# A change to a kernel

A Trainium2 kernel in Tile for eight cores. Each change is traced through the code before it is run; then its result is given, and at the end why.

## The inputs

From the reference program:

~~~python
kernel_name = 'mk_vit_tower_d1_tok_img1024_r4_b50127'
~~~

The reference program's inputs, by name, type and shape, before any split over the cores:

~~~text
x: bfloat16 [64, 3, 96, 96]
L0_tok_W: bfloat16 [256, 768]
L0_tok_b: bfloat16 [256]
L0_tok_class_token: bfloat16 [1, 1, 256]
L0_tok_pos_embedding: bfloat16 [1, 37, 256]
L0_attn_Wq: bfloat16 [256, 256]
L0_attn_bq: bfloat16 [256]
L0_attn_Wk: bfloat16 [256, 256]
L0_attn_bk: bfloat16 [256]
L0_attn_Wv: bfloat16 [256, 256]
L0_attn_bv: bfloat16 [256]
L0_attn_Wo: bfloat16 [256, 256]
L0_attn_bo: bfloat16 [256]
L0_attn_R: bfloat16 [16, 16]
L0_ffn_rms_w: bfloat16 [256]
L0_ffn_gate_w: bfloat16 [8, 256]
L0_ffn_W1: bfloat16 [8, 256, 1024]
L0_ffn_b1: bfloat16 [8, 1024]
L0_ffn_W2: bfloat16 [8, 1024, 256]
L0_ffn_b2: bfloat16 [8, 256]
~~~

## The kernel

This version passes the check below.

~~~python
import numpy as np
import ml_dtypes
import concourse.bass as bass
from concourse import mybir
from concourse.libnrt import ArmIdentity, get_dma_mask_from_physical
F32 = mybir.dt.float32
FR = mybir.dt.float32r
BF = mybir.dt.bfloat16
F16 = mybir.dt.float16
I32 = mybir.dt.int32
ALU = mybir.AluOpType
ACT = mybir.ActivationFunctionType
AX = mybir.AxisListType
ENG = mybir.EngineType
PSUM = bass.MemoryType.PSUM
NB = 8
S = 38
T = NB * S
GR = [(0, 3), (3, 3), (6, 2)]
E = 8
CAP = 296
def input_shard_spec():
    return {"x": (("core_a", "core_b", "hbm"), None, None, None)}
def _consts():
    bf = ml_dtypes.bfloat16
    i = np.arange(128)
    c1 = np.eye(128, dtype=np.float32).astype(bf)
    c = np.zeros((128, 4 * 128), np.float32)
    c[:, 0:128] = (i[:, None] // 16) == (i[None, :] // 16)
    c[:, 128:256] = i[:, None] < i[None, :]
    for t in range(114):
        n = t % S
        if n < 37:
            c[n, 256 + t] = 1
            c[37, 256 + t] = n > 0
            c[38, 256 + t] = n == 0
    c[0:16, 384:512] = np.arange(16)[:, None] == (i[None, :] % 16)
    f = np.zeros((128, 168), np.float32)
    for t in range(114):
        f[t, t // S] = (t % S) < 37
        f[t, 3] = (t % S) < 37
    f[:, 4] = 1e-5
    f[:, 5] = 1e-11
    f[:, 6] = 1e-8
    f[:, 7] = i
    f[:, 8] = i + 128
    f[:, 9] = i + 256
    for g, (_, nb) in enumerate(GR):
        f[:, 10 + g] = np.where((i < nb * S) & (i % S < 37), -1e20, 1e20)
    f[:, 16:144] = np.eye(128)
    f[:, 144:168] = np.arange(24) % 8 != 0
    iota = np.broadcast_to(np.arange(CAP, dtype=np.float16), (128, CAP)).copy()
    return c1, c.astype(bf), f, iota
def kernel(tc, ins, outs):
    nc = tc.nc
    out = outs[0]
    c1_d, c2_d, cf_d, io_d = _consts()
    c1_d = nc.inline_tensor(c1_d, name="c1_c")
    c2_d = nc.inline_tensor(c2_d, name="c2_c")
    cf_d = nc.inline_tensor(cf_d, name="cf_c")
    io_d = nc.inline_tensor(io_d, name="io_c")
    V, A, P, G = nc.vector, nc.scalar, nc.tensor, nc.gpsimd
    SP = nc.sync
    from contextlib import ExitStack
    st = ExitStack()
    with st:
        sb = st.enter_context(tc.tile_pool(name="sb", bufs=1))
        wk = st.enter_context(tc.tile_pool(name="wk", bufs=3))
        x = ins["x"]
        xsb = [sb.tile([72, 16 * 96], BF, name=f"x{g}", tag="x3", bufs=6) for g in range(2)]
        wt_sb = sb.tile([128, 2, 768], BF, name="wt_sb", tag="x3", bufs=6)
        wa = {n: sb.tile([128, 2, 256], BF, name=f"w{n}_sb") for n in "qkvo"}
        idt = sb.tile([128, 128], BF, name="idt")
        c2 = sb.tile([128, 512], BF, name="c2")
        cf = sb.tile([128, 168], F32, name="cf")
        iota = sb.tile([128, CAP], F16, name="iota")
        p39 = sb.tile([39, 256], BF, name="p39")
        b6 = sb.tile([6, 128], BF, name="b6")
        rms8 = sb.tile([8, 256], BF, name="rms8")
        r16 = sb.tile([16, 16], BF, name="r16")
        rows = sb.tile([1, 2, 256], BF, name="rows")
        gw = sb.tile([8, 256], BF, name="gw")
        b2 = sb.tile([8, 256], BF, name="b2")
        b1 = sb.tile([128, 1024], BF, name="b1")
        w1 = [sb.tile([128, 2, 1024], BF, name=f"w1_{e}") for e in range(E)]
        w2 = [sb.tile([128, 8, 256], BF, name=f"w2_{e}") for e in range(E)]
        def ldx(g):
            SP.dma_start(out=xsb[g][:], in_=x[4 * g:4 * g + 4].rearrange("b c (gh ph) w -> (b c gh) (ph w)", ph=16))
        def ldw(eng, n):
            eng.dma_start(out=wa[n][:], in_=ins[f"L0_attn_W{n}"][:, :].rearrange("(t p) k -> p t k", p=128))
        A.dma_start(out=idt[:], in_=c1_d[:, :])
        ldx(0)
        ldx(1)
        A.dma_start(out=wt_sb[:], in_=ins["L0_tok_W"][:, :].rearrange("(t p) k -> p t k", p=128))
        A.preload_act_table_set("natural_log_exp_and_others")
        SP.dma_start(out=c2[:], in_=c2_d[:, :])
        ldw(SP, "k")
        SP.dma_start(out=p39[0:37, :], in_=ins["L0_tok_pos_embedding"][0])
        ldw(SP, "q")
        SP.dma_start(out=cf[:], in_=cf_d[:, :])
        ldw(SP, "v")
        ldw(SP, "o")
        wz = sb.tile([128, 256], BF, name="wz")
        V.memset(wz[:], 0.0)
        G.dma_start(out=p39[37:38, :], in_=ins["L0_tok_b"][:].unsqueeze(0))
        G.dma_start(out=p39[38:39, :], in_=ins["L0_tok_class_token"][0])
        G.dma_start(out=b6[0:2, :], in_=ins["L0_attn_bq"][:].rearrange("(t p) -> t p", p=128))
        G.dma_start(out=b6[2:4, :], in_=ins["L0_attn_bk"][:].rearrange("(t p) -> t p", p=128))
        G.dma_start(out=r16[:], in_=ins["L0_attn_R"][:, :])
        G.dma_start(out=b6[4:6, :], in_=ins["L0_ffn_rms_w"][:].rearrange("(t p) -> t p", p=128))
        pt = sb.tile([128, 2, 3, T], BF, name="pt")
        ptz = pt[:].rearrange("p h c (b s) -> p (h c b) s", s=S)
        V.memset(ptz[:, :, 0:1], 0.0)
        V.memset(ptz[:, :, 37:38], 0.0)
        ones = sb.tile([128, 128], BF, name="ones")
        V.memset(ones[:], 1.0)
        onesf = sb.tile([128, 8], F32, name="onesf")
        V.memset(onesf[:], 1.0)
        G.dma_start(out=rows[:, 0, :], in_=ins["L0_attn_bv"][:].unsqueeze(0))
        G.dma_start(out=rows[:, 1, :], in_=ins["L0_attn_bo"][:].unsqueeze(0))
        G.dma_start(out=gw[:], in_=ins["L0_ffn_gate_w"][:, :])
        G.dma_start(out=rms8[:], in_=ins["L0_ffn_rms_w"][:].unsqueeze(0).to_broadcast([8, 256]))
        G.dma_start(out=iota[:], in_=io_d[:, :])
        G.dma_start(out=b2[:], in_=ins["L0_ffn_b2"][:, :])
        G.memset(b1[:], 0.0)
        G.dma_start(out=b1[0:8, :], in_=ins["L0_ffn_b1"][:, :])
        for e in range(E):
            SP.dma_start(out=w1[e][:], in_=ins["L0_ffn_W1"][e].rearrange("(t p) f -> p t f", p=128))
            SP.dma_start(out=w2[e][:], in_=ins["L0_ffn_W2"][e].rearrange("(t p) d -> p t d", p=128))
        idb = idt[:]
        blk = c2[:, 0:128]
        tri = c2[:, 128:256]
        e39 = c2[0:39, 256:384]
        rep = c2[0:16, 384:512]
        idf = cf[:, 16:144]
        bdn = sb.tile([128, 128], FR, name="bdn")
        bd1 = sb.tile([128, 128], FR, name="bd1")
        idr = sb.tile([128, 128], FR, name="idr")
        xh = sb.tile([128, 3, 256], BF, name="xh")
        G.tensor_scalar(bdn[:], blk, -1.0 / 32.0, None, op0=ALU.mult)
        G.tensor_copy(bd1[:], blk)
        G.memset(xh[96:128, 0:2, :], 0.0)
        G.memset(xh[64:128, 2, :], 0.0)
        G.tensor_copy(idr[:], idf)
        gc = sb.tile([8, 256], F32, name="gc")
        gm = sb.tile([8, 1], F32, name="gm")
        G.tensor_tensor(gc[:], gw[:], rms8[:], op=ALU.mult)
        V.tensor_reduce(gm[:], gc[:], axis=AX.X, op=ALU.add)
        G.tensor_scalar(gm[:], gm[:], 1.0 / 256, None, op0=ALU.mult)
        G.tensor_scalar(gc[:], gc[:], gm[:, 0:1], None, op0=ALU.subtract)
        h2 = sb.tile([128, 3, 256], F32, name="h2")
        G.memset(h2[96:128, 0:2, :], 0.0)
        G.memset(h2[64:128, 2, :], 0.0)
        psF = st.enter_context(tc.tile_pool(name="psF", bufs=1, space=PSUM))
        psA_cm = tc.tile_pool(name="psA", bufs=4, space=PSUM)
        psA = psA_cm.__enter__()
        def bank(shape, dt=F32):
            return psA.tile(shape, dt, tag="b", name="bank")
        hp0 = psF.tile([128, 256], F32, tag="f0", name="hp0")
        hp1 = psF.tile([128, 256], F32, tag="f1", name="hp1")
        hp2 = psF.tile([128, 256], F32, tag="f3", name="hp2")
        fill = psF.tile([128, 256], F32, tag="f2", name="fill")
        hps = [hp0[:], hp1[:], hp2[:]]
        def warm(n):
            for _ in range(n):
                P.matmul(fill[:], wz[:, 0:128], wz[:], start=True, stop=True)
        warm(12)
        wtT = sb.tile([128, 6, 256], BF, name="wtT", tag="x3", bufs=6)
        def xpose(g):
            xp = sb.tile([72, 6, 16, 16], BF, name=f"xp{g}", tag="x3", bufs=6)
            xv = xsb[g][:].rearrange("p (ph gw pw) -> p gw ph pw", ph=16, gw=6)
            V.tensor_copy(xp[:, 0:4], xv[:, 0:4])
            A.copy(xp[:, 4:6], xv[:, 4:6])
            for hh in range(2):
                tp = bank([128, 6, 72], BF)
                for gwi in range(6):
                    P.transpose(tp[:, gwi, :], xp[:, gwi, hh * 8:(hh + 1) * 8, :].rearrange("p a b -> p (a b)"), idb[0:72, 0:72])
                src = tp[:].rearrange("p gw (b c gh) -> p c b gh gw", b=4, c=3)
                dst = pt[:, hh].rearrange("p c (b s) -> p c b s", s=S)[:, :, 4 * g:4 * g + 4, 1:37].rearrange(
                    "p c b (gh gw) -> p c b gh gw", gh=6)
                for c in range(3):
                    if (c + hh) % 2 == 0:
                        V.tensor_copy(dst[:, c], src[:, c])
                    else:
                        A.copy(dst[:, c], src[:, c])
        def wpose(h):
            tp = bank([128, 3, 256], BF)
            for k in range(3):
                for t in range(2):
                    P.transpose(tp[:, k, t * 128:(t + 1) * 128], wt_sb[:, t, (h * 3 + k) * 128:(h * 3 + k + 1) * 128], idb)
            if h == 0:
                V.tensor_copy(wtT[:, h * 3:h * 3 + 3, :], tp[:])
            else:
                A.copy(wtT[:, h * 3:h * 3 + 3, :], tp[:])
        xpose(0)
        xpose(1)
        wpose(0)
        wpose(1)
        wT = {}
        def apose(n, eng):
            wT[n] = sb.tile([128, 2, 256], FR, name=f"wT{n}")
            tp = bank([128, 2, 256], BF)
            for k in range(2):
                for t in range(2):
                    P.transpose(tp[:, k, t * 128:(t + 1) * 128], wa[n][:, t, k * 128:(k + 1) * 128], idb)
            if eng is A:
                A.copy(wT[n][:], tp[:])
            else:
                V.tensor_copy(wT[n][:], tp[:])
        apose("k", A)
        apose("q", V)
        apose("v", A)
        apose("o", A)
        xlT = sb.tile([128, 2, T], FR, name="xlT")
        for g, (b0, nb) in enumerate(GR):
            m, t0 = nb * S, b0 * S
            hp = hps[g]
            P.matmul(hp[0:m, :], e39[:, 0:m], p39[:], start=True, stop=False)
            for hh in range(2):
                for c in range(3):
                    P.matmul(hp[0:m, :], pt[:, hh, c, t0:t0 + m], wtT[:, c * 2 + hh, :], start=False, stop=(hh == 1 and c == 2))
        xls = []
        mvs = []
        for g, (b0, nb) in enumerate(GR):
            m = nb * S
            s6 = wk.tile([128, 6], F32, name="l16")
            mv = wk.tile([128, 2], F32, name="l1mv")
            V.bn_stats(s6[0:m, :], hps[g][0:m, :])
            V.bn_aggr(mv[0:m, :], s6[0:m, :])
            mvs.append(mv)
            rs = wk.tile([128, 1], F32, name="rs")
            A.activation(rs[0:m], mv[0:m, 1:2], ACT.Ln, bias=cf[0:m, 4:5])
            A.activation(rs[0:m], rs[0:m], ACT.Exp, scale=-0.5)
            xl = wk.tile([128, 256], F32, name="xl")
            V.tensor_scalar(xl[0:m, :], hps[g][0:m, :], mv[0:m, 0:1], rs[0:m, 0:1], op0=ALU.subtract, op1=ALU.mult)
            xls.append(xl)
            if g == 0:
                mp = bank([128, 6], BF)
                P.transpose(mp[:], b6[:], idb[0:6, 0:6])
                bqk = sb.tile([128, 6], F32, name="bqk")
                V.tensor_copy(bqk[:], mp[:])
                rp = bank([128, 128])
                P.matmul(rp[:].rearrange("p (h d) -> p h d", h=8), rep, r16[:].unsqueeze(1).to_broadcast([16, 8, 16]), start=True, stop=True)
                bdr = sb.tile([128, 128], FR, name="bdr")
                V.scalar_tensor_tensor(bdr[:], rp[:], 0.25, blk, op0=ALU.mult, op1=ALU.mult)
        for g, (b0, nb) in enumerate(GR):
            m, t0 = nb * S, b0 * S
            tp = bank([128, 2, 128])
            for k in range(2):
                P.transpose(tp[:, k, 0:m], xls[g][0:m, k * 128:(k + 1) * 128], idf[0:m, 0:m])
            if g == 1:
                V.tensor_copy(xlT[:, :, t0:t0 + m], tp[:, :, 0:m])
            else:
                A.copy(xlT[:, :, t0:t0 + m], tp[:, :, 0:m])
        qk = {}
        def proj(n, bi):
            raw = sb.tile([128, 2, T], FR, name=f"{n}T", tag="q", bufs=4)
            sq = sb.tile([128, 2, T], FR, name=f"{n}sq", tag="q", bufs=4)
            for o in range(2):
                pq = bank([128, T])
                for k in range(2):
                    P.matmul(pq[:], wT[n][:, k, o * 128:(o + 1) * 128], xlT[:, k, :], start=(k == 0), stop=(k == 1))
                A.activation(sq[:, o, :], pq[:], ACT.Square, bias=bqk[:, bi + o:bi + o + 1])
                V.tensor_scalar(raw[:, o, :], pq[:], bqk[:, bi + o:bi + o + 1], None, op0=ALU.add)
            qk[n] = (raw, sq)
        kp = sb.tile([128, 3, 256], FR, name="kp")
        vs = sb.tile([128, 3, 256], F32, name="vs")
        vx = sb.tile([128, 3, 4, 256], FR, name="vx", tag="v12")
        qp = sb.tile([128, 2, T], FR, name="qp")
        zb = sb.tile([128, 2, T], F32, name="zb")
        proj("k", 2)
        for g, (b0, nb) in enumerate(GR):
            m, t0 = nb * S, b0 * S
            vv = bank([128, 256])
            P.matmul(vv[0:m, :], ones[0:1, 0:m], rows[:, 0, :], start=True, stop=False)
            for k in range(2):
                P.matmul(vv[0:m, :], xlT[:, k, t0:t0 + m], wT["v"][:, k, :], start=False, stop=(k == 1))
            A.copy(vs[0:m, g, :], vv[0:m, :])
            for b in range(nb):
                (G if (g, b) in ((0, 2), (1, 2)) else V).tensor_scalar(vx[0:m, g, b, :], vs[0:m, g, :], cf[0:m, b:b + 1], None, op0=ALU.mult)
        proj("q", 0)
        for g, (b0, nb) in enumerate(GR):
            m, t0 = nb * S, b0 * S
            kk = bank([128, 256])
            for o in range(2):
                P.matmul(kk[0:m, o * 128:(o + 1) * 128], qk["k"][0][:, o, t0:t0 + m], bdr[:], start=True, stop=False)
                P.matmul(kk[0:m, o * 128:(o + 1) * 128], qk["k"][1][:, o, t0:t0 + m], bdn[:], start=False, stop=True)
            A.activation(kp[0:m, g, :], kk[0:m, :], ACT.Exp)
        for o in range(2):
            pq = bank([128, T])
            P.matmul(pq[:], bdr[:], qk["q"][0][:, o, :], start=True, stop=False)
            P.matmul(pq[:], bdn[:], qk["q"][1][:, o, :], start=False, stop=True)
            A.activation(qp[:, o, :], pq[:], ACT.Exp)
        oT = sb.tile([128, 2, T], FR, name="oT")
        kvb = sb.tile([128, 2, NB, 128], FR, name="kvb", tag="t8", bufs=2)
        pks = {}
        for g, (b0, nb) in enumerate(GR):
            m = nb * S
            for o in range(2):
                pk = bank([128, nb, 128])
                P.matmul(pk[:], kp[0:m, g, o * 128:(o + 1) * 128], vx[0:m, g, 0:nb, o * 128:(o + 1) * 128], start=True, stop=True)
                V.tensor_tensor(kvb[:, o, b0:b0 + nb, :], pk[:], blk.unsqueeze(1).to_broadcast([128, nb, 128]), op=ALU.mult)
            if g == 0:
                for o in range(2):
                    pd = bank([128, T])
                    P.matmul(pd[:], bd1[:], qp[:, o, :], start=True, stop=True)
                    A.activation(zb[:, o, :], pd[:], ACT.Ln, bias=cf[:, 6:7])
                    A.activation(zb[:, o, :], zb[:, o, :], ACT.Exp, scale=-1.0)
            if g == 1:
                gp = bank([128, 2, 8])
                for k in range(2):
                    P.transpose(gp[:, k, :], gc[:, k * 128:(k + 1) * 128], idf[0:8, 0:8])
                gT = sb.tile([128, 2, 8], F32, name="gT")
                A.copy(gT[:], gp[:])
        po = [bank([128, T]) for _ in range(2)]
        for g, (b0, nb) in enumerate(GR):
            m, t0 = nb * S, b0 * S
            for o in range(2):
                for b in range(b0, b0 + nb):
                    P.matmul(po[o][:, b * S:(b + 1) * S], kvb[:, o, b, :], qp[:, o, b * S:(b + 1) * S], start=True, stop=True)
                V.tensor_tensor(oT[:, o, t0:t0 + m], po[o][:, t0:t0 + m], zb[:, o, t0:t0 + m], op=ALU.mult)
        for g, (b0, nb) in enumerate(GR):
            m, t0 = nb * S, b0 * S
            P.matmul(hps[g][0:m, :], ones[0:1, 0:m], rows[:, 1, :], start=False, stop=False, skip_group_check=True)
            for o in range(2):
                P.matmul(hps[g][0:m, :], oT[:, o, t0:t0 + m], wT["o"][:, o, :], start=False, stop=(o == 1), skip_group_check=True)
        lg = bank([128, 3, 9])
        mx = sb.tile([128, 3], F32, name="mx")
        eq = sb.tile([128, 3, 8], F32, name="eq")
        ohb = sb.tile([128, 3, 8], BF, name="ohb")
        oh9 = sb.tile([128, 3, 9], BF, name="oh9")
        ohi, ohx = oh9[:, :, 1:9], oh9[:, :, 0:8]
        G.memset(oh9[:], 0.0)
        sc = sb.tile([128, 3], F32, name="sc")
        G.memset(sc[:], 0.0)
        P.matmul(lg[:, :, 8], idf, cf[:, 10:13], start=True, stop=True)
        for g, (b0, nb) in enumerate(GR):
            m = nb * S
            A.copy(h2[0:m, g, :], hps[g][0:m, :])
            tp = bank([128, 2, 128])
            for k in range(2):
                P.transpose(tp[:, k, :], h2[:, g, k * 128:(k + 1) * 128], idf)
            xT = wk.tile([128, 2, 128], F32, name="xT")
            A.copy(xT[:], tp[:])
            for k in range(2):
                P.matmul(lg[:, g, 0:8], xT[:, k, :], gT[:, k, :], start=(k == 0), stop=(k == 1))
        V.tensor_reduce(mx[:], lg[:], axis=AX.X, op=ALU.max)
        V.tensor_tensor(eq[:], lg[:, :, 0:8], mx[:].unsqueeze(2).to_broadcast([128, 3, 8]), op=ALU.is_ge)
        for g in range(3):
            V.tensor_tensor_scan(oh9[:, g, 1:9], onesf[:], eq[:, g, :], 0.0, op0=ALU.mult, op1=ALU.max)
        V.tensor_tensor(ohb[:], ohi, ohx, op=ALU.subtract)
        cnt = bank([128, 8])
        for g in range(3):
            P.matmul(cnt[:], ones[:], ohb[:, g, :], start=(g == 0), stop=(g == 2))
        cum = bank([128, 4, 8])
        for g in range(3):
            for g2 in range(3):
                P.matmul(cum[:, g, :], ones[:], ohi[:, g2, :] if g2 < g else ohx[:, g2, :], start=(g2 == 0), stop=False)
            P.matmul(cum[:, g, :], tri, ohb[:, g, :], start=False, stop=True)
        for g2 in range(3):
            P.matmul(cum[:, 3, :], ones[:], ohx[:, g2, :], start=(g2 == 0), stop=(g2 == 2))
        regs = sb.tile([128, 16], I32, name="regs")
        V.tensor_scalar(regs[:, 0:8], cnt[:], 1.0, None, op0=ALU.max)
        lt = sb.tile([128, 3, 8], F32, name="lt")
        slot = sb.tile([128, 3], F32, name="slot")
        V.tensor_tensor(lt[:], cum[:, 0:3, :], ohb[:], op=ALU.mult)
        V.tensor_reduce(slot[:], lt[:], axis=AX.X, op=ALU.add)
        sl = sb.tile([128, 3, CAP], BF, name="sl")
        for g in range(3):
            V.tensor_scalar(sl[:, g, :], iota[:], slot[:, g:g + 1], cf[:, 3:4], op0=ALU.is_equal, op1=ALU.mult)
        V.tensor_copy(regs[:, 8:16], cum[:, 3, :])
        for g, (b0, nb) in enumerate(GR):
            m = nb * S
            s6 = wk.tile([128, 6], F32, name="l26")
            mv = wk.tile([128, 2], F32, name="l2mv")
            V.bn_stats(s6[0:m, :], hps[g][0:m, :])
            V.bn_aggr(mv[0:m, :], s6[0:m, :])
            A.activation(sc[0:m, g:g + 1], mv[0:m, 1:2], ACT.Ln, bias=cf[0:m, 5:6], scale=1.0 + 1e-6)
            A.activation(sc[0:m, g:g + 1], sc[0:m, g:g + 1], ACT.Exp, scale=-0.5)
            if g == 0:
                V.tensor_scalar(xh[0:m, g, :], hps[g][0:m, :], mv[0:m, 0:1], sc[0:m, g:g + 1], op0=ALU.subtract, op1=ALU.mult)
            else:
                nms = wk.tile([128, 1], F32, name="nms")
                V.scalar_tensor_tensor(nms[0:m], mv[0:m, 0:1], -1.0, sc[0:m, g:g + 1], op0=ALU.mult, op1=ALU.mult)
                A.activation(xh[0:m, g, :], hps[g][0:m, :], ACT.Identity, scale=sc[0:m, g:g + 1], bias=nms[0:m, 0:1])
        ld = sb.tile([128, 3, 9], F32, name="ld")
        ex = sb.tile([128, 3, 9], F32, name="ex")
        V.tensor_tensor(ld[:], lg[:], mx[:].unsqueeze(2).to_broadcast([128, 3, 9]), op=ALU.subtract)
        for g in range(3):
            A.activation(ex[:, g, :], ld[:, g, :], ACT.Exp, scale=sc[:, g:g + 1])
        tc.keep_in_program_order(A.preload_act_table_set("silu_and_others"))
        den = sb.tile([128, 3], F32, name="den")
        score = sb.tile([128, 3], F32, name="score")
        V.tensor_reduce(den[:], ex[:], axis=AX.X, op=ALU.add)
        V.reciprocal(score[:], den[:])
        xst = sb.tile([128, 2, 2 * CAP], BF, name="xst")
        G.memset(xst[:, :, CAP:], 0.0)
        for k in range(2):
            px = psF.tile([128, CAP], F32, tag=f"f{k}", name=f"px{k}")
            for g in range(3):
                P.matmul(px[:], xh[:, g, k * 128:(k + 1) * 128], sl[:, g, :], start=(g == 0), stop=(g == 2))
            if k == 0:
                A.activation(xst[:, k, 0:CAP], px[:], ACT.Copy, scale=bqk[:, 4:5])
            else:
                V.tensor_scalar(xst[:, k, 0:CAP], px[:], bqk[:, 5:6], None, op0=ALU.mult)
        slr = sb.tile([128, 3], FR, name="slr")
        V.tensor_copy(slr[:], slot[:])
        slT = sb.tile([128, 3, T], BF, name="slT")
        ohT = sb.tile([8, T], BF, name="ohT")
        warm(80)
        tps = psF.tile([128, T], F32, tag="f2", name="tps")
        tpo = psF.tile([8, T], BF, tag="f1", name="tpo")
        for g, (b0, nb) in enumerate(GR):
            m, t0 = nb * S, b0 * S
            P.matmul(tps[:, t0:t0 + m], slr[0:m, g:g + 1].to_broadcast([m, 128]), idr[0:m, 0:m], start=True, stop=True)
            P.transpose(tpo[:, t0:t0 + m], ohb[0:m, g, :], idb[0:m, 0:m])
        psA_cm.__exit__(None, None, None)
        psB_cm = tc.tile_pool(name="psB", bufs=1, space=PSUM, reuse_waits="tile")
        psB = psB_cm.__enter__()
        hpt = [psB.tile([128, 2, 512], F32, name=f"hp{i}") for i in range(2)]
        yp = [psF.tile([128, 512], F32, tag="f3", name="yp0"), psF.tile([128, 512], F32, tag="f0", name="yp1")]
        for d in range(2):
            P.matmul(yp[d][:, 0:256], wz[:, 0:128], wz[:], start=True, stop=True)
            P.matmul(yp[d][:, 256:CAP], wz[:, 0:128], wz[:, 0:CAP - 256], start=True, stop=True)
        ys = sb.tile([128, 2, CAP * 2], BF, name="ys")
        _, stv = nc.values_load_multi_w_load_instructions(regs[0:1, 8:16], engines=[ENG.DVE], min_val=0, max_val=CAP,
                                                          skip_runtime_bounds_check_because="prefix sums of counts that add up to CAP")
        _, cnts = nc.values_load_multi_w_load_instructions(regs[0:1, 0:8], engines=[ENG.PE, ENG.Activation], min_val=1, max_val=CAP,
                                                           skip_runtime_bounds_check_because="counts of at most CAP tokens, clamped to 1 from below")
        shP = [P.shape_register(e) for e in range(E)]
        shB = [P.shape_register(E + e) for e in range(E)]
        shA = [A.shape_register(e) for e in range(E)]
        xs = [sb.tile([128, 2, CAP], BF, name=f"xs{e}", tag="x3" if e < 6 else "q", bufs=6 if e < 6 else 4) for e in range(E)]
        hs = [sb.tile([128, 8, 512], BF, name=f"hs{i}", tag="t8", bufs=2) for i in range(2)]
        def pick(e):
            V.tensor_copy(xs[e][:], xst[:, :, bass.ds(stv[e], CAP) if e else slice(0, CAP)])
        def up(e):
            P.move_shape([shP[e], shB[e]], [[(1, cnts[e])], [(0, cnts[e])]])
            A.move_shape([shA[e]], [[(1, cnts[e]), (512, 2)]])
            for jj in range(4):
                hp = hpt[jj % 2]
                for j2 in range(2):
                    j = jj * 2 + j2
                    o = hp[:, j2, 0:CAP].shape_from_register(shP[e])
                    P.matmul(o, b1[:, j * 128:(j + 1) * 128], idt[:, e:e + 1].to_broadcast([128, CAP]).shape_from_register(shB[e]), start=True, stop=False)
                    for k in range(2):
                        P.matmul(o, w1[e][:, k, j * 128:(j + 1) * 128], xs[e][:, k, :].shape_from_register(shP[e]), start=False, stop=(k == 1))
                A.activation(hs[e % 2][:, jj * 2:jj * 2 + 2, :].shape_from_register(shA[e]),
                             hp[:].shape_from_register(shA[e]), ACT.Silu)
        def down(e):
            for d in range(2):
                for j in range(8):
                    P.matmul(yp[d][:, 0:CAP].shape_from_register(shP[e]), w2[e][:, j, d * 128:(d + 1) * 128],
                             hs[e % 2][:, j, 0:CAP].shape_from_register(shP[e]), start=(j == 0), stop=(j == 7))
                V.tensor_copy(ys[:, d, bass.ds(stv[e], CAP) if e else slice(0, CAP)], yp[d][:, 0:CAP])
        for e in range(E):
            pick(e)
        for i in range(3):
            V.tensor_scalar(slT[:, i, :], tps[:], cf[:, 7 + i:8 + i], None, op0=ALU.is_equal)
        V.tensor_copy(ohT[:], tpo[:])
        up(0)
        for e in range(E):
            if e + 1 < E:
                up(e + 1)
            down(e)
        psB_cm.__exit__(None, None, None)
        psC = st.enter_context(tc.tile_pool(name="psC", bufs=2, space=PSUM, reuse_waits="tile"))
        KT = [(0, 128), (128, 128), (256, 40)]
        yt = sb.tile([128, 3, 256], BF, name="yt")
        for i, (k0, kn) in enumerate(KT):
            tp = psC.tile([128, 256], BF, tag="t", name="tpy")
            for d in range(2):
                P.transpose(tp[0:kn, d * 128:(d + 1) * 128], ys[:, d, k0:k0 + kn], idb)
            if i == 1:
                V.tensor_copy(yt[0:kn, i, :], tp[0:kn, :])
            else:
                A.copy(yt[0:kn, i, :], tp[0:kn, :])
        res = sb.tile([128, 3, 256], BF, name="res")
        G.memset(res[:], 0.0)
        for g, (b0, nb) in enumerate(GR):
            m, t0 = nb * S, b0 * S
            py = psC.tile([128, 256], F32, tag="p", name="py")
            P.matmul(py[0:m, :], ohT[:, t0:t0 + m], b2[:], start=True, stop=False)
            for i, (k0, kn) in enumerate(KT):
                P.matmul(py[0:m, :], slT[0:kn, i, t0:t0 + m], yt[0:kn, i, :], start=False, stop=(i == 2))
            V.scalar_tensor_tensor(res[0:m, g, :], py[0:m, :], score[0:m, g:g + 1], h2[0:m, g, :], op0=ALU.mult, op1=ALU.add)
        every = sb.tile([128, 3, 8, 256], BF, name="every", tag="v12")
        G.memset(every[:], 0.0)
        with tc.collective(replica_groups=[list(range(8))], shared_outs=[every[:]], sems=3) as cc:
            by_logical = {ArmIdentity(k, n=128).logical: ArmIdentity(k, n=128).pa for k in range(128)}
            for arm in tc.SwitchCoreId([ENG.Pool], n=128):
                r = arm.logical % 8
                base = arm.logical - r
                pas = [by_logical[base + i] for i in range(8)]
                for g in range(3):
                    cc.remote_dma(every[:, g, r, :], res[:, g, :], remote_sem=cc.sems[g], pid=pas[0].pnc, routing_id=pas[0].rid,
                                  dma_engine_mask=get_dma_mask_from_physical(arm.pa.phys, pas[0].phys))
                if r == 0:
                    total = sum(bin(get_dma_mask_from_physical(p.phys, pas[0].phys)).count("1") for p in pas)
                    for g in range(3):
                        cc.wait_inc(cc.sems[g], total, acquire=[every[:, g]])
        ov = out[:, :, :].rearrange("(r b) n d -> n r b d", r=8)
        for b in range(NB):
            g, bl = b // 3, b % 3
            (nc.sync if b % 2 else nc.scalar).dma_start(out=ov[:, :, b, :], in_=every[bl * S:bl * S + 37, g, :, :])
~~~

## The check

Each version is built for the chip and then run in the instruction-level simulator with its race detector on. The run must end, and the outputs must be finite and agree with the reference within bounds. A version can fail by a data race, a semaphore race, a deadlock, NaN or inf, wrong values, a read of memory that it has not written, or a refusal by the build. The simulator fills memory that was never written with NaN and refuses most reads of bytes that still belong to an earlier tile. Tile gives a tile its slot at its first write; tiles of one tag take their slots in the order in which the code first writes them, while other ready work may be reordered; a deadlock over slots is found when the kernel is built. The race detector takes semaphore waits and drains, with what follows from them, as order. Queue order serves between TensorE's matmuls and transposes, except in the row-tile case below; on another engine it does not order a compute instruction's write after an earlier compute instruction's read, whatever the distance. It also counts as data races, when nothing orders them, two engines on one PSUM bank and 32-partition quadrant, reads included; two matmuls from different row tiles of one tiling mode into one bank and quadrant; and two Pool instructions in which different Q7 cores both read or both write the same 16 partitions, the cores being counted from each operand's start partition. A wait on an engine's compute instruction covers its earlier compute instructions. Most reads of SBUF or PSUM bytes last written under another tensor's name are refused, padding included.

## Change 1, to the kernel above

~~~diff
--- before.py
+++ after.py
@@ -81,7 +81,7 @@
         rows = sb.tile([1, 2, 256], BF, name="rows")
         gw = sb.tile([8, 256], BF, name="gw")
         b2 = sb.tile([8, 256], BF, name="b2")
-        b1 = sb.tile([128, 1024], BF, name="b1")
+        b1 = sb.tile([8, 1024], BF, name="b1")
         w1 = [sb.tile([128, 2, 1024], BF, name=f"w1_{e}") for e in range(E)]
         w2 = [sb.tile([128, 8, 256], BF, name=f"w2_{e}") for e in range(E)]
         def ldx(g):
@@ -122,8 +122,7 @@
         G.dma_start(out=rms8[:], in_=ins["L0_ffn_rms_w"][:].unsqueeze(0).to_broadcast([8, 256]))
         G.dma_start(out=iota[:], in_=io_d[:, :])
         G.dma_start(out=b2[:], in_=ins["L0_ffn_b2"][:, :])
-        G.memset(b1[:], 0.0)
-        G.dma_start(out=b1[0:8, :], in_=ins["L0_ffn_b1"][:, :])
+        G.dma_start(out=b1[:], in_=ins["L0_ffn_b1"][:, :])
         for e in range(E):
             SP.dma_start(out=w1[e][:], in_=ins["L0_ffn_W1"][e].rearrange("(t p) f -> p t f", p=128))
             SP.dma_start(out=w2[e][:], in_=ins["L0_ffn_W2"][e].rearrange("(t p) d -> p t d", p=128))
@@ -161,16 +160,16 @@
         hp2 = psF.tile([128, 256], F32, tag="f3", name="hp2")
         fill = psF.tile([128, 256], F32, tag="f2", name="fill")
         hps = [hp0[:], hp1[:], hp2[:]]
-        def warm(n):
+        def warm(n, n_=256):
             for _ in range(n):
-                P.matmul(fill[:], wz[:, 0:128], wz[:], start=True, stop=True)
+                P.matmul(fill[:, 0:n_], wz[:, 0:128], wz[:, 0:n_], start=True, stop=True)
         warm(12)
         wtT = sb.tile([128, 6, 256], BF, name="wtT", tag="x3", bufs=6)
         def xpose(g):
             xp = sb.tile([72, 6, 16, 16], BF, name=f"xp{g}", tag="x3", bufs=6)
             xv = xsb[g][:].rearrange("p (ph gw pw) -> p gw ph pw", ph=16, gw=6)
-            V.tensor_copy(xp[:, 0:4], xv[:, 0:4])
-            A.copy(xp[:, 4:6], xv[:, 4:6])
+            V.tensor_copy(xp[:, 0:3], xv[:, 0:3])
+            V.tensor_copy(xp[:, 3:6], xv[:, 3:6])
             for hh in range(2):
                 tp = bank([128, 6, 72], BF)
                 for gwi in range(6):
@@ -179,7 +178,7 @@
                 dst = pt[:, hh].rearrange("p c (b s) -> p c b s", s=S)[:, :, 4 * g:4 * g + 4, 1:37].rearrange(
                     "p c b (gh gw) -> p c b gh gw", gh=6)
                 for c in range(3):
-                    if (c + hh) % 2 == 0:
+                    if c == 1:
                         V.tensor_copy(dst[:, c], src[:, c])
                     else:
                         A.copy(dst[:, c], src[:, c])
@@ -211,6 +210,16 @@
         apose("q", V)
         apose("v", A)
         apose("o", A)
+        mp = bank([128, 6], BF)
+        P.transpose(mp[:], b6[:], idb[0:6, 0:6])
+        bqk = sb.tile([128, 6], F32, name="bqk")
+        A.copy(bqk[:], mp[:])
+        rp = bank([128, 128])
+        P.matmul(rp[:].rearrange("p (h d) -> p h d", h=8), rep, r16[:].unsqueeze(1).to_broadcast([16, 8, 16]), start=True, stop=True)
+        rps = sb.tile([128, 128], F32, name="rps")
+        A.activation(rps[:], rp[:], ACT.Copy, scale=0.25)
+        bdr = sb.tile([128, 128], FR, name="bdr")
+        G.tensor_tensor(bdr[:], rps[:], blk, op=ALU.mult)
         xlT = sb.tile([128, 2, T], FR, name="xlT")
         for g, (b0, nb) in enumerate(GR):
             m, t0 = nb * S, b0 * S
@@ -234,15 +243,6 @@
             xl = wk.tile([128, 256], F32, name="xl")
             V.tensor_scalar(xl[0:m, :], hps[g][0:m, :], mv[0:m, 0:1], rs[0:m, 0:1], op0=ALU.subtract, op1=ALU.mult)
             xls.append(xl)
-            if g == 0:
-                mp = bank([128, 6], BF)
-                P.transpose(mp[:], b6[:], idb[0:6, 0:6])
-                bqk = sb.tile([128, 6], F32, name="bqk")
-                V.tensor_copy(bqk[:], mp[:])
-                rp = bank([128, 128])
-                P.matmul(rp[:].rearrange("p (h d) -> p h d", h=8), rep, r16[:].unsqueeze(1).to_broadcast([16, 8, 16]), start=True, stop=True)
-                bdr = sb.tile([128, 128], FR, name="bdr")
-                V.scalar_tensor_tensor(bdr[:], rp[:], 0.25, blk, op0=ALU.mult, op1=ALU.mult)
         for g, (b0, nb) in enumerate(GR):
             m, t0 = nb * S, b0 * S
             tp = bank([128, 2, 128])
@@ -310,15 +310,20 @@
                 gp = bank([128, 2, 8])
                 for k in range(2):
                     P.transpose(gp[:, k, :], gc[:, k * 128:(k + 1) * 128], idf[0:8, 0:8])
+                bp = bank([128, 8, 8], BF)
+                for j in range(8):
+                    P.transpose(bp[:, j, :], b1[:, j * 128:(j + 1) * 128], idb[0:8, 0:8])
+                b1T = sb.tile([128, 8, 8], F32, name="b1T")
+                A.copy(b1T[:], bp[:])
                 gT = sb.tile([128, 2, 8], F32, name="gT")
                 A.copy(gT[:], gp[:])
-        po = [bank([128, T]) for _ in range(2)]
-        for g, (b0, nb) in enumerate(GR):
-            m, t0 = nb * S, b0 * S
+        for g, (b0, nb) in enumerate(GR):
+            m, t0 = nb * S, b0 * S
+            po = bank([128, 2, 128])
             for o in range(2):
-                for b in range(b0, b0 + nb):
-                    P.matmul(po[o][:, b * S:(b + 1) * S], kvb[:, o, b, :], qp[:, o, b * S:(b + 1) * S], start=True, stop=True)
-                V.tensor_tensor(oT[:, o, t0:t0 + m], po[o][:, t0:t0 + m], zb[:, o, t0:t0 + m], op=ALU.mult)
+                for b in range(nb):
+                    P.matmul(po[:, o, b * S:(b + 1) * S], kvb[:, o, b0 + b, :], qp[:, o, (b0 + b) * S:(b0 + b + 1) * S], start=True, stop=True)
+            V.tensor_tensor(oT[:, :, t0:t0 + m], po[:, :, 0:m], zb[:, :, t0:t0 + m], op=ALU.mult)
         for g, (b0, nb) in enumerate(GR):
             m, t0 = nb * S, b0 * S
             P.matmul(hps[g][0:m, :], ones[0:1, 0:m], rows[:, 1, :], start=False, stop=False, skip_group_check=True)
@@ -361,6 +366,8 @@
             P.matmul(cum[:, 3, :], ones[:], ohx[:, g2, :], start=(g2 == 0), stop=(g2 == 2))
         regs = sb.tile([128, 16], I32, name="regs")
         V.tensor_scalar(regs[:, 0:8], cnt[:], 1.0, None, op0=ALU.max)
+        _, cnts = nc.values_load_multi_w_load_instructions(regs[0:1, 0:8], engines=[ENG.PE, ENG.Activation], min_val=1, max_val=CAP,
+                                                           skip_runtime_bounds_check_because="counts of at most CAP tokens, clamped to 1 from below")
         lt = sb.tile([128, 3, 8], F32, name="lt")
         slot = sb.tile([128, 3], F32, name="slot")
         V.tensor_tensor(lt[:], cum[:, 0:3, :], ohb[:], op=ALU.mult)
@@ -369,6 +376,8 @@
         for g in range(3):
             V.tensor_scalar(sl[:, g, :], iota[:], slot[:, g:g + 1], cf[:, 3:4], op0=ALU.is_equal, op1=ALU.mult)
         V.tensor_copy(regs[:, 8:16], cum[:, 3, :])
+        _, stv = nc.values_load_multi_w_load_instructions(regs[0:1, 8:16], engines=[ENG.DVE], min_val=0, max_val=CAP,
+                                                          skip_runtime_bounds_check_because="prefix sums of counts that add up to CAP")
         for g, (b0, nb) in enumerate(GR):
             m = nb * S
             s6 = wk.tile([128, 6], F32, name="l26")
@@ -396,7 +405,7 @@
         xst = sb.tile([128, 2, 2 * CAP], BF, name="xst")
         G.memset(xst[:, :, CAP:], 0.0)
         for k in range(2):
-            px = psF.tile([128, CAP], F32, tag=f"f{k}", name=f"px{k}")
+            px = psF.tile([128, CAP], F32, tag="f3" if k else "f0", name=f"px{k}")
             for g in range(3):
                 P.matmul(px[:], xh[:, g, k * 128:(k + 1) * 128], sl[:, g, :], start=(g == 0), stop=(g == 2))
             if k == 0:
@@ -407,7 +416,7 @@
         V.tensor_copy(slr[:], slot[:])
         slT = sb.tile([128, 3, T], BF, name="slT")
         ohT = sb.tile([8, T], BF, name="ohT")
-        warm(80)
+        warm(60, 128)
         tps = psF.tile([128, T], F32, tag="f2", name="tps")
         tpo = psF.tile([8, T], BF, tag="f1", name="tpo")
         for g, (b0, nb) in enumerate(GR):
@@ -417,36 +426,27 @@
         psA_cm.__exit__(None, None, None)
         psB_cm = tc.tile_pool(name="psB", bufs=1, space=PSUM, reuse_waits="tile")
         psB = psB_cm.__enter__()
-        hpt = [psB.tile([128, 2, 512], F32, name=f"hp{i}") for i in range(2)]
+        hpt = [psB.tile([128, 512], F32, name=f"hpt{i}") for i in range(4)]
         yp = [psF.tile([128, 512], F32, tag="f3", name="yp0"), psF.tile([128, 512], F32, tag="f0", name="yp1")]
         for d in range(2):
-            P.matmul(yp[d][:, 0:256], wz[:, 0:128], wz[:], start=True, stop=True)
-            P.matmul(yp[d][:, 256:CAP], wz[:, 0:128], wz[:, 0:CAP - 256], start=True, stop=True)
+            V.memset(yp[d][:, 0:CAP], 0.0)
         ys = sb.tile([128, 2, CAP * 2], BF, name="ys")
-        _, stv = nc.values_load_multi_w_load_instructions(regs[0:1, 8:16], engines=[ENG.DVE], min_val=0, max_val=CAP,
-                                                          skip_runtime_bounds_check_because="prefix sums of counts that add up to CAP")
-        _, cnts = nc.values_load_multi_w_load_instructions(regs[0:1, 0:8], engines=[ENG.PE, ENG.Activation], min_val=1, max_val=CAP,
-                                                           skip_runtime_bounds_check_because="counts of at most CAP tokens, clamped to 1 from below")
         shP = [P.shape_register(e) for e in range(E)]
-        shB = [P.shape_register(E + e) for e in range(E)]
         shA = [A.shape_register(e) for e in range(E)]
         xs = [sb.tile([128, 2, CAP], BF, name=f"xs{e}", tag="x3" if e < 6 else "q", bufs=6 if e < 6 else 4) for e in range(E)]
         hs = [sb.tile([128, 8, 512], BF, name=f"hs{i}", tag="t8", bufs=2) for i in range(2)]
         def pick(e):
             V.tensor_copy(xs[e][:], xst[:, :, bass.ds(stv[e], CAP) if e else slice(0, CAP)])
         def up(e):
-            P.move_shape([shP[e], shB[e]], [[(1, cnts[e])], [(0, cnts[e])]])
-            A.move_shape([shA[e]], [[(1, cnts[e]), (512, 2)]])
-            for jj in range(4):
-                hp = hpt[jj % 2]
-                for j2 in range(2):
-                    j = jj * 2 + j2
-                    o = hp[:, j2, 0:CAP].shape_from_register(shP[e])
-                    P.matmul(o, b1[:, j * 128:(j + 1) * 128], idt[:, e:e + 1].to_broadcast([128, CAP]).shape_from_register(shB[e]), start=True, stop=False)
-                    for k in range(2):
-                        P.matmul(o, w1[e][:, k, j * 128:(j + 1) * 128], xs[e][:, k, :].shape_from_register(shP[e]), start=False, stop=(k == 1))
-                A.activation(hs[e % 2][:, jj * 2:jj * 2 + 2, :].shape_from_register(shA[e]),
-                             hp[:].shape_from_register(shA[e]), ACT.Silu)
+            P.move_shape([shP[e]], [[(1, cnts[e])]])
+            A.move_shape([shA[e]], [[(1, cnts[e])]])
+            for j in range(8):
+                hp = hpt[j % 4]
+                for k in range(2):
+                    P.matmul(hp[:, 0:CAP].shape_from_register(shP[e]), w1[e][:, k, j * 128:(j + 1) * 128],
+                             xs[e][:, k, :].shape_from_register(shP[e]), start=(k == 0), stop=(k == 1))
+                A.activation(hs[e % 2][:, j, 0:CAP].shape_from_register(shA[e]), hp[:, 0:CAP].shape_from_register(shA[e]),
+                             ACT.Silu, bias=b1T[:, j, e:e + 1])
         def down(e):
             for d in range(2):
                 for j in range(8):
@@ -467,23 +467,24 @@
         psC = st.enter_context(tc.tile_pool(name="psC", bufs=2, space=PSUM, reuse_waits="tile"))
         KT = [(0, 128), (128, 128), (256, 40)]
         yt = sb.tile([128, 3, 256], BF, name="yt")
+        res = sb.tile([128, 3, 256], BF, name="res")
+        G.memset(res[:], 0.0)
+        pys = [psF.tile([128, 256], F32, tag="f2", name="py2") if g == 2 else psC.tile([128, 256], F32, tag="p", name="py") for g in range(3)]
+        for g, (b0, nb) in enumerate(GR):
+            P.matmul(pys[g][0:nb * S, :], ohT[:, b0 * S:(b0 + nb) * S], b2[:], start=True, stop=False)
         for i, (k0, kn) in enumerate(KT):
-            tp = psC.tile([128, 256], BF, tag="t", name="tpy")
+            tp = psF.tile([128, 256], BF, tag="f1", name="tpy2") if i == 2 else psC.tile([128, 256], BF, tag="t", name="tpy")
             for d in range(2):
                 P.transpose(tp[0:kn, d * 128:(d + 1) * 128], ys[:, d, k0:k0 + kn], idb)
             if i == 1:
                 V.tensor_copy(yt[0:kn, i, :], tp[0:kn, :])
             else:
                 A.copy(yt[0:kn, i, :], tp[0:kn, :])
-        res = sb.tile([128, 3, 256], BF, name="res")
-        G.memset(res[:], 0.0)
-        for g, (b0, nb) in enumerate(GR):
-            m, t0 = nb * S, b0 * S
-            py = psC.tile([128, 256], F32, tag="p", name="py")
-            P.matmul(py[0:m, :], ohT[:, t0:t0 + m], b2[:], start=True, stop=False)
+        for g, (b0, nb) in enumerate(GR):
+            m, t0 = nb * S, b0 * S
             for i, (k0, kn) in enumerate(KT):
-                P.matmul(py[0:m, :], slT[0:kn, i, t0:t0 + m], yt[0:kn, i, :], start=False, stop=(i == 2))
-            V.scalar_tensor_tensor(res[0:m, g, :], py[0:m, :], score[0:m, g:g + 1], h2[0:m, g, :], op0=ALU.mult, op1=ALU.add)
+                P.matmul(pys[g][0:m, :], slT[0:kn, i, t0:t0 + m], yt[0:kn, i, :], start=False, stop=(i == 2))
+            V.scalar_tensor_tensor(res[0:m, g, :], pys[g][0:m, :], score[0:m, g:g + 1], h2[0:m, g, :], op0=ALU.mult, op1=ALU.add)
         every = sb.tile([128, 3, 8, 256], BF, name="every", tag="v12")
         G.memset(every[:], 0.0)
         with tc.collective(replica_groups=[list(range(8))], shared_outs=[every[:]], sems=3) as cc:
~~~

### Trace

1. The hunks in order.
- `b1` shrinks from [128, 1024] to [8, 1024]; its memset goes and one DMA fills it.
- `warm` gains a width on `fill` (tag f2).
- `xpose`: both `xp` copies go to V, split 0:3 and 3:6; the `pt` copies go to V for c == 1, else A.
- `mp`, `rp`, `bqk`, `bdr` move before the patch matmuls; `bdr` now goes through `rps` on A, then G.
- `bp` and `b1T` are new; `po` becomes one [128, 2, 128] bank per group.
- The loads of `cnts` and `stv` move up.
- `px0`, `px1` move to tags f0, f3; `warm(60, 128)`.
- `hpt` becomes four one-bank tiles; `yp` is cleared by V; `shB` goes; the bias moves into the Silu.
- The tail: `pys` start early, `py2` in f2, `tpy2` in f1, `res` memset earlier.

2. `b1`. Does any line still read rows 8 to 127? The old bias matmul `b1[:, j * 128:(j + 1) * 128]` is gone. The one reader is `P.transpose(bp[:, j, :], b1[:, j*128:(j+1)*128], idb[0:8, 0:8])`, which takes 8 rows, all filled by `G.dma_start(out=b1[:], ...)`. j = 0 reads columns 0:128, j = 3 384:512, j = 7 896:1024. Each output is 8 even bf16 columns, j*16 bytes into the bank. The Trainium skill on PSUM says such a transpose writes pairs as aligned 4-byte words and lands correctly for even unit-step runs. No slot is misplaced.

3. `b1T`. All 64 columns of `bp` are written, and `A.copy(b1T[:], bp[:])` makes an F32 [128, 8, 8]. Element [p, j, e] is b1[e, j*128+p], which is what the Silu bias `b1T[:, j, e:e + 1]` needs for block j of expert e. Could `gp` and `bp` jam the four "b" slots? `gp` is held while `bp` is written; two slots remain for the `pk` tiles, and both copies on A need only PE work already issued. No cycle.

4. `xpose`. Together 0:3 and 3:6 cover the six columns of `xp` read by gwi = 0..5. For hh = 0 and 1, c = 0, 1, 2 is each copied once to `pt`. V and A both read bank `tp`; Tile tracks same-bank pairs of two engines and orders them. Closed.

5. Moved `mp` and `rp`. `b6` is filled by three DMAs of rows 0:2, 2:4, 4:6; `r16` and `c2` by theirs. `A.copy(bqk[:], mp[:])` and `A.activation(rps[:], rp[:], ACT.Copy, scale=0.25)` read PSUM on ACT, which is legal. Does G touch PSUM? `G.tensor_tensor(bdr[:], rps[:], blk, ...)` has `rps`, `blk` and `bdr`, all SBUF, all starting at partition 0. Its value is 0.25 * R * mask, as before. F32 with BF inputs pass through fp32 arithmetic. Its neighbours on G are the `h2` memsets and the `vx` products; it shares no bytes with them. The `h2` memsets start at 96 and 64, so core numbering differs from `bdr`'s, but the tensors are different memory. The readers of `bdr` are matmuls that Tile makes wait on G.

6. `po`. For g = 0: nb = 3, m = 114, columns 0:38, 38:76, 76:114 for each o; for g = 2: nb = 2, columns 0:76. The read `po[:, :, 0:m]` takes exactly these. Each matmul has start=True, which clears bits over the bank, but nothing accumulates, so earlier data stays. `qp[:, o, (b0 + b) * S:...]` gives the same tokens; `zb` and `oT` slices match t0. One PSUM input only. All 304 columns of `oT` are filled.

7. Register loads. `cnts` reads regs[0:1, 0:8] right after `V.tensor_scalar(regs[:, 0:8], cnt[:], ...)`; `stv` reads 8:16 after `V.tensor_copy(regs[:, 8:16], cum[:, 3, :])`. Do PE or ACT stall on something behind them? `cnt` and `cum` come from matmuls issued earlier, and V's write needs no later PE or ACT work. No cycle.

8. psF tags. f0: hp0, px0, yp1. f3: hp2, px1, yp0. f1: hp1, tpo, tpy2. f2: fill, tps, py2. px0 needs hp0's readers (`h2` copy, bn_stats, `xh`), all before it. px1 needs hp2's readers, among them the `xh` activation for g = 2, which even px0's third matmul already needs. `tpo` waits for hp1's `xh`. fill's last write, warm at 0:128, precedes tps on PE. Every handover goes forward.

9. `yp`. `V.memset(yp[d][:, 0:CAP], 0.0)` writes 296 F32 words, legal on V, after the px readers release the slots. The first `down(0)` writes cnt columns with start at j = 0, then V copies 0:CAP. Are columns beyond cnt defined? They hold the memset zeros, under the same name. For a middle e they hold finite products from earlier experts or, where no earlier expert reached, still the memset zeros, which the next expert's copy at stv[e+1] overwrites; the last real token falls below CAP. A memset sets no written-bits, but start=True on the first matmul does not rely on them.

10. `up`. j = 0..7 uses hpt[j % 4]; j = 4 returns to bank 0 after the Silu of j = 0. PE writes cnt columns and ACT reads the same cnt via `shA`, whose shape now is (1, cnt), the same one-dimensional form as `shP`. `hs` receives cnt columns and `down` reads cnt columns of 0:CAP. hs[e % 2] is rewritten by up(e + 2), traced after down(e). Four hpt banks plus four psF banks make eight. The bias was bf16 in both forms, and silu(in + bias) equals the former sum.

11. Tail. pys[0], pys[1] take both "p" slots, py2 takes f2 after `slT` read tps; tpy takes both "t" slots, tpy2 takes f1 after `ohT` read tpo. psC adds four banks to psF's four. `start=True` on the b2 matmul opens each bank; the transposes between go to other banks, so the Trainium skill's bank-wide bit clearing cannot touch the open sums. The accumulation covers i = 0, 1, 2 with kn = 128, 128, 40, all from row 0. The `res` memset precedes the V writes and both are tracked.

12. SBUF growth is `rps` 512 bytes and `b1T` 256 bytes per partition; small.

13. Weighing: no step left a fault. The riskiest access is V's read of `yp[d][:, 0:CAP]` beyond cnt, closed by `V.memset(yp[d][:, 0:CAP], 0.0)`; next is the shared use of f1 and f2 in the tail, closed by the earlier reads into `ohT` and `slT`. The forecast is a pass.

Verdict before the run: it passes the check (chance of passing: 86 in 100).

### Result

The version passed the check.

## Why change 1 passed

A near version read memory that it had not written, or went out of bounds:

~~~text
concourse.bass_interp.WorkerFailure: Worker process crashed during simulation: 1 (exit code 1), 2 (exit code 1), 3 (exit code 1), 4 (exit code 1), 5 (exit code 1), 6 (exit code 1), 7 (exit code 1), 8 (exit code 1)
Worker 1 raised RuntimeError: Attempt to read data for psum tensor yp0_773 (id: 59) accessed memory that's potentially conflicting with
- px1_688 (line 408, id: 52)
(The other workers' errors are in this exception's `raised`, and on stderr.)
~~~

From that version to this one:

~~~diff
--- before.py
+++ after.py
@@ -429,4 +429,6 @@
         hpt = [psB.tile([128, 512], F32, name=f"hpt{i}") for i in range(4)]
         yp = [psF.tile([128, 512], F32, tag="f3", name="yp0"), psF.tile([128, 512], F32, tag="f0", name="yp1")]
+        for d in range(2):
+            V.memset(yp[d][:, 0:CAP], 0.0)
         ys = sb.tile([128, 2, CAP * 2], BF, name="ys")
         shP = [P.shape_register(e) for e in range(E)]
~~~

The place most likely to break is the slot handover from `px0`/`px1` to `yp1`/`yp0`. With `tag="f3" if k else "f0"` the change moves `px1` from f1 to f3 and leaves `px0` in f0, so both `yp` tiles inherit bytes that the `px` matmuls wrote under another name. `down(e)` writes only `cnts[e]` columns through `shape_from_register(shP[e])`, yet `V.tensor_copy(ys[:, d, ...], yp[d][:, 0:CAP])` reads all 296.

Two lines keep that read legal: `V.memset(yp[d][:, 0:CAP], 0.0)` for d = 0 and 1. They write every column that the copy reads under the `yp` names before the first `down`. In the kernel before the change the two dummy matmuls per d, over 0:256 and 256:CAP, did this.

The near version differs only by lacking the memset loop. Its run stopped with a read of `yp0_773` conflicting with `px1_688`: both carry tag f3, so the message names the pair. The message does not name the reading instruction, but the copy in `down` is the only line that reads `yp`.

The deciding rule is the check's: most reads of bytes last written under another tensor's name are refused, this copy's among them. The memset need not set written-bits, because each `down` group opens with `start=(j == 0)`; the Trainium skill on PSUM says VectorE writes never change them.

On a chip. No chip run of this version is shown, and a pass in the simulator leaves that open.

The trace in hindsight. The forecast was right. Step 9 decided it: it asked whether columns beyond `cnt` are defined and closed that with the memset, "under the same name"; step 13 ranked the same access first. Step 8 had already traced `px0` and `px1` into f0 and f3 and on to `yp1` and `yp0`.

Recounted, the eight banks of step 10, the four psC banks of step 11 and the 512 and 256 bytes of step 12 hold. Step 1 is wrong on one point: `px0` was in f0 before the change, and only `px1` moves. Step 5 clears the `h2` memsets beside `bdr` on the ground that the tensors are different memory; the check's rule on Pool cores goes by partitions, not bytes, so that ground does not serve. The kernel before the change already had such neighbours, as the `xh` memset at 96 after the copy into `bd1`, and passed. The result settles, for the build and the simulator, the slot order in step 8, the `gp`/`bp` slots in step 3 and the register loads in step 7.

To carry over. When a change removes or replaces the full-width first write of a PSUM tile in a reused slot, and later writes have a register-held width while the read is full width, check that some line still writes every read column under that tile's name.
